# A change to a kernel

A Trainium2 kernel in raw Bass. Each change is traced through the code before it is run; then its result is given, and at the end why.

## The inputs

From the reference program:

~~~python
kernel_name = 'mk_gnn_preln_d1_gnn_r32_abf1c4'
~~~

The reference program's inputs, by name, type and shape:

~~~text
x: float32 [3125, 160]
src: int32 [53125]
dst: int32 [53125]
edge_attr_3: float32 [53125, 3]
edge_attr_64: float32 [53125, 64]
L0_gnn_W_skip0: float32 [64, 96]
L0_gnn_W_skip1: float32 [32, 32]
L0_gnn_W_nl0: float32 [64, 64]
L0_gnn_W_nl1: float32 [32, 32]
L0_gnn_W_fc1: float32 [64, 64]
L0_gnn_W_fc2: float32 [64, 224]
L0_gnn_W_out_s: float32 [96, 96]
L0_gnn_W_out_v: float32 [128, 32]
~~~

## The kernel

This version passes the check below. Parts that the changes do not touch are left out, as marked.

~~~python
from contextlib import ExitStack
import numpy as np
import concourse.bass as bass
from concourse import mybir
ALU = mybir.AluOpType
ACT = mybir.ActivationFunctionType
AXX = mybir.AxisListType.X
F32 = mybir.dt.float32
I32 = mybir.dt.int32
P = 128
N = 3125
E = 53125
S, V = 64, 32
F = S + 3 * V
FE = 64
NT = -(-N // P)
NPAD = NT * P
TILES = 416
HALF = TILES // 2
J = 4
GROUPS = TILES // J
BLOCKS = GROUPS // 2
UNROLL = 4
GE = J * P
SO = S + V
M = SO + 3 * V
TABLE_ROWS = NPAD + P
DOT, SC, VE, CR, G_END = 0, V, V + S, V + S + 3 * V, V + S + 6 * V
E_W1, E_V, E_END = V + S, V + 2 * S, V + 2 * S + 6 * V
CHUNKS = ((0, E_W1), (E_W1, E_V + 2 * V), (E_V + 2 * V, E_END))
ROWS = tuple(b - a for a, b in CHUNKS)
Q = M
OUTS = M + V
CH = 5
EPS = 1e-5
W_FC1 = 0
W_FC2 = W_FC1 + P
W_MA = W_FC2 + 2 * S + 3 * V
W_MB = W_MA + SO
W_MC = W_MB + 3 * V
W_NS = W_MC + 3 * V
W_NV = W_NS + SO + S
W_ID = W_NV + 6 * V
W_LT = W_ID + P
W_DUMP = W_LT + P
W_END = W_DUMP + 1
NFC2 = 2 * S + 3 * V
STEPS = NT // CH
SCALES = ((0, 1), (1, 3), (3, 5))
LAST = [slice(a, min(a + n, NT)) for a, n in ((0, 5), (5, 5), (10, 5), (15, 5), (20, 3), (23, 2))]
TABLES = 2
ZR = 7
ZERO_RUNS = [(a, min(a + ZR, TABLE_ROWS // P)) for a in range(0, TABLE_ROWS // P, ZR)]
EARLY_GROUPS = 2
LEAD, LAG = 3, 4
WARM_UP = 2
PEEL = 2
TAIL = 4
def valid(k, n):
    return not isinstance(k, int) or 0 <= k < n
def build_program(nc, x, wpack, edge_t, nodes_to, nodes_from, nodes_row, edge_vec, out):
    table = nc.dram_tensor("node_table", [NPAD, F], F32, kind="Internal").ap()
    sums = [nc.dram_tensor(f"sums_{j}", [TABLE_ROWS, M], F32, kind="Internal").ap() for j in range(TABLES)]
    with ExitStack() as ctx:
        def sb(name, shape, dt=F32):
            return ctx.enter_context(nc.sbuf_tensor(name, shape, dt))
        def ps(name, shape):
            return ctx.enter_context(nc.psum_tensor(name, shape, F32))
        def sem(name):
            return ctx.enter_context(nc.semaphore(name))
        w = sb("w", [P, W_END])
        ident = w[:, W_ID:W_ID + P]
        lower = w[:, W_LT:W_LT + P]
        x_sb = sb("x_sb", [P, NT, F])
        h_sb = sb("h_sb", [P, NT, F])
        node_out = sb("node_out", [P, NT, S + M + 3 * V])
        bn = sb("bn", [P, NT, 6])
        mean_var = sb("mean_var", [P, NT, 2])
        node_std = sb("node_std", [P, 5, NT])
        eps = sb("eps", [P, 2])
        hT = sb("hT", [P, NT, 2, P])
        zeros = sb("zeros", [P, ZR, M])
        rhat = sb("rhat", [P, TILES, 5])
        ef = sb("ef", [P, 2, GE])
        to_idx = sb("to_idx", [P, 2, 2 * J], I32)
        from_col = sb("from_col", [P, 2, 2 * J], I32)
        from_row = sb("from_row", [P, 2, 2 * GE], I32)
        hid = sb("hid", [P, 2, GE])
        rows = sb("rows", [P, UNROLL, J, G_END])
        products_space = sb("products_space", [P, 3 * J * 3 * V + 2 * J * E_END])
        crs = products_space[:, 0:3 * J * 3 * V].rearrange("p (n j f) -> p n j f", n=3, j=J)
        prod = products_space[:, 3 * J * 3 * V:].rearrange("p (k j f) -> p k j f", k=2, j=J)
# ... lines 93 to 95 left out
        same = sb("same", [P, 2, J, P])
        before = sb("before", [P, 2, J, P])
        key = sb("key", [P, 3, 2, J])
        to_add = sb("to_add", [P, UNROLL, J, M])
        add_idx = sb("add_idx", [P, UNROLL, J], I32)
        vec = msg[:, :, :, :].rearrange("p k j f -> p (k j f)")[:, 0:3 * TILES].rearrange("p (t i) -> p t i", i=3)
        vlen = to_add[:, :, :, :].rearrange("p u j m -> p (u j m)")[:, 0:5 * TILES].rearrange("p (k t) -> p k t", k=5)
        hid_ps = ps("hid_ps", [P, GE])
        w_ps = [ps(f"w_ps{k}", [P, GE]) for k in range(2)]
        t_ps = [ps(f"t_ps{k}", [P, GE]) for k in range(2)]
# ... lines 106 to 109 left out
        zero_set, zeroed, scaled = sem("zero_set"), sem("zeroed"), sem("scaled")
# ... lines 111 to 113 left out
        turned, turned_sb, projected, rows_ready, table_out, skip_out = (
            sem(n) for n in ("turned", "turned_sb", "projected", "rows_ready", "table_out", "skip_out"))
        sq_ready, len_ready, rhat_ready = (
            sem(n) for n in ("sq_ready", "len_ready", "rhat_ready"))
        features_in = [sem(f"features_in{k}") for k in range(2)]
        from_in = [sem(f"from_in{k}") for k in range(2)]
        to_in = [sem(f"to_in{k}") for k in range(2)]
        gathered = [sem(f"gathered{u}") for u in range(UNROLL)]
        products, crossed = sem("products"), sem("crossed")
        fc1_done, hid_ready, fc2_done, prod_ready = (
            sem(n) for n in ("fc1_done", "hid_ready", "fc2_done", "prod_ready"))
        prod_turned, pT_ready = sem("prod_turned"), sem("pT_ready")
        out_done, out_copied, radial_ready, msg_ready = (
            sem(n) for n in ("out_done", "out_copied", "radial_ready", "msg_ready"))
        same_ready, repeats_ready, idx_ready = sem("same_ready"), sem("repeats_ready"), sem("idx_ready")
        summed, sums_ready, passed = sem("summed"), sem("sums_ready"), sem("passed")
        added = [sem(f"added{j}") for j in range(J)]
        tables_in = [sem(f"tables_in{c}") for c in range(len(LAST))]
        total_ready, gate_ready, gated, out_ready, stored = (
            sem(n) for n in ("total_ready", "gate_ready", "gated", "out_ready", "stored"))
        x_d = x.rearrange("(p t) f -> p t f", t=NT)
        out_d = out.rearrange("(p t) f -> p t f", t=NT)
        table_d = table.rearrange("(p t) f -> p t f", t=NT)
        sums_d = [s[0:NPAD, :].rearrange("(p t) m -> p t m", t=NT) for s in sums]
        spent = node_out[:, :, :].rearrange("p t f -> p (t f)")
        spent_h = h_sb[:, :, :].rearrange("p t f -> p (t f)")
        size = TABLES * CH * M
        part = [flat[:, k * size:(k + 1) * size].rearrange("p (j t m) -> p j t m", j=TABLES, t=CH)
                for flat, k in ((spent, 0), (spent, 1), (spent, 2), (spent, 3), (spent_h, 0), (spent_h, 1))]
        gates = to_add[:, :, :, :].rearrange("p u j m -> p (u j m)")[:, 0:NT * SO].rearrange("p (t s) -> p t s", s=SO)
        def step_of(c):
            return slice(c * CH, (c + 1) * CH)
        block = ctx.enter_context(nc.Block())
        @block.sync
        def _(sp):
            for c in range(STEPS):
                sp.dma_start(x_sb[:, step_of(c), :], x_d[:, step_of(c), :]).then_inc(x_in[c], 16)
                if c == 0:
                    sp.dma_start(w[:], wpack).then_inc(w_in, 16)
                if c == 1:
                    sp.dma_start(vec, edge_vec).then_inc(vec_in, 16)
            def load_to(b, par, i):
                if valid(b - 2, BLOCKS):
                    sp.wait_ge(gathered[2 * par + 1], 16 * J * i)
                sp.dma_start(to_idx[:, par, :], nodes_to[:, bass.ds(b * 2 * J, 2 * J)]).then_inc(to_in[par], 16)
            def load_features(b, par):
                if valid(b - 2, BLOCKS):
                    sp.wait_ge(fc1_done, b - 1)
                sp.dma_start(ef[:, par, :], edge_t[:, bass.ds(b * GE, GE)]).then_inc(features_in[par], 16)
            def load_from(b, par):
                if valid(b - 2, BLOCKS):
                    sp.wait_ge(idx_ready, 2 * b - 2)
                sp.dma_start(from_col[:, par, :], nodes_from[:, bass.ds(b * 2 * J, 2 * J)]).then_inc(from_in[par], 16)
                sp.dma_start(from_row[:, par, :],
                             nodes_row[:, bass.ds(b * 2 * GE, 2 * GE)].partition_broadcast(P)
                             ).then_inc(from_in[par], 16)
            for b in range(2):
                load_to(b, b, 0)
                load_features(b, b)
            load_from(0, 0)
            sp.wait_ge(zero_set, 1)
            for a, e in ZERO_RUNS:
                sp.dma_start(sums[1].rearrange("(p t) m -> p t m", p=P)[:, a:e, :],
                             zeros[:, 0:e - a, :]).then_inc(zeroed, 16)
            sp.dma_start(sums[0][NPAD:TABLE_ROWS, :], zeros[:, 0, :]).then_inc(zeroed, 16)
            for c in range(STEPS):
                sp.wait_ge(rows_ready, (c + 1) * CH)
                sp.dma_start(table_d[:, step_of(c), :], node_out[:, step_of(c), SO:SO + F]).then_inc(table_out, 16)
                sp.dma_start(sums_d[0][:, step_of(c), 0:SO], node_out[:, step_of(c), 0:SO]).then_inc(skip_out, 16)
                sp.dma_start(sums_d[0][:, step_of(c), SO:M], node_out[:, step_of(c), SO + F:]).then_inc(skip_out, 16)
            load_to(2, 0, 1)
            load_features(2, 0)
            load_from(1, 1)
            load_to(3, 1, 1)
            load_features(3, 1)
            load_from(2, 0)
            with sp.Fori(2, BLOCKS // 2) as i:
                for par in range(2):
                    load_to(2 * i + par, par, i)
                    load_features(2 * i + par, par)
                    load_from(2 * i + par - 1, 1 - par)
            load_from(BLOCKS - 1, 1)
            def load_sums(c, j):
                n = LAST[c].stop - LAST[c].start
                sp.dma_start(part[c][:, j, 0:n], sums_d[j][:, LAST[c], :]).then_inc(tables_in[c], 16)
            for j in range(TABLES):
                sp.wait_ge(added[j], 16 * GROUPS)
                sp.wait_ge(added[j + 2], 16 * GROUPS)
                load_sums(0, j)
            for c in range(1, len(LAST)):
                for j in range(TABLES):
                    load_sums(c, j)
            for c, tt in enumerate(LAST):
                sp.wait_ge(out_ready, c + 1)
                sp.dma_start(out_d[:, tt, :], x_sb[:, tt, :]).then_inc(stored, 16)
            sp.wait_ge(stored, 16 * len(LAST))
        @block.gpsimd
        def _(pool):
# ... lines 212 to 215 left out
            ins.then_inc(sq_ready, 1)
            pool.wait_ge(sq_ready, 1)
            nc.gpsimd.tensor_tensor(vlen[:, 2, :], vlen[:, 2, :], vlen[:, 3, :], ALU.add).then_inc(sq_ready, 1)
            pool.wait_ge(sq_ready, 2)
            nc.gpsimd.tensor_tensor(vlen[:, 0, :], vlen[:, 2, :], vlen[:, 4, :], ALU.add).then_inc(sq_ready, 1)
            def tick():
                pool.sem_inc(passed, 1)
            def gather(g, u, j, i):
                if not valid(g, GROUPS):
                    return
                par, h = u // 2, u % 2
                if j == 0:
                    if h == 0:
                        pool.wait_ge(to_in[par], 16 * (i + 1))
                    if valid(g - UNROLL, GROUPS):
                        pool.wait_ge(prod_ready, 2 * (g - UNROLL) + 2)
                        tick()
                    else:
                        pool.wait_ge(table_out, 16 * STEPS)
                pool.indirect_dma_start(
                    rows[:, u, j, SC:CR], None, table,
                    bass.IndirectOffsetOnAxis(ap=to_idx[:, par, h * J + j:h * J + j + 1], axis=0),
                ).then_inc(gathered[u], 16)
            def scatter(g, u, j):
                if not valid(g, GROUPS):
                    return
                if j == 0:
                    pool.wait_ge(idx_ready, g + 1)
                if j % 2 == 0:
                    pool.wait_ge(sums_ready, 2 * g + 1 + j // 2)
                if j >= TABLES:
                    pool.wait_ge(added[j - TABLES], 16 * (g + 1))
                    tick()
                elif valid(g - 1, GROUPS):
                    pool.wait_ge(added[j + TABLES], 16 * g)
                    tick()
                else:
                    pool.wait_ge(zeroed, 16 * (len(ZERO_RUNS) + 1))
                    pool.wait_ge(skip_out, 16 * 2 * STEPS)
                pool.indirect_dma_start(
                    sums[j % TABLES], bass.IndirectOffsetOnAxis(ap=add_idx[:, u, j:j + 1], axis=0),
                    to_add[:, u, j, :], None, compute_op=ALU.add,
                ).then_inc(added[j], 16)
            def steps(i):
                for u in range(UNROLL):
                    g = UNROLL * i + u
                    for j in range(J):
                        gather(g + LEAD, (u + LEAD) % UNROLL, j, i + (u + LEAD) // UNROLL)
                        scatter(g - LAG, (u - LAG) % UNROLL, j)
            for u in range(LEAD):
                for j in range(J):
                    gather(u, u, j, 0)
            for i in range(PEEL):
                steps(i)
            with pool.Fori(PEEL, GROUPS // UNROLL - 1) as i:
                steps(i)
            steps(GROUPS // UNROLL - 1)
            for g in range(GROUPS - LAG, GROUPS):
                for j in range(J):
                    scatter(g, g % UNROLL, j)
        @block.tensor
        def _(pe):
            pe.wait_ge(w_in, 16)
# ... lines 279 to 366 left out
            def step(i, u):
                g = UNROLL * i + u
                u1, u2, u3 = (u - 1) % UNROLL, (u - 2) % UNROLL, (u - 3) % UNROLL
                turn(g - 1, u1, 0)
                fc2(g, u, 0, 2 * i + u // 2)
                outputs(g - 2, u2, 0)
                turn(g - 1, u1, 1)
                fc2(g, u, 1, 2 * i + u // 2)
                merge(g - 3, u3, 0)
                outputs(g - 2, u2, 1)
                turn(g - 1, u1, 2)
                if u % 2 == 1:
                    fc1(2 * i + u // 2 + 1, (u // 2 + 1) % 2, i + u // 3)
                merge(g - 3, u3, 1)
# ... lines 381 to 389 left out
        def _(act):
# ... lines 391 to 398 left out
            def copy_node(t):
                act.wait_ge(turned, t + 1)
                nc.scalar.activation(hT[0:3 * V, t, :, :],
                                     t_ps[t % 2][0:3 * V, 0:2 * P].rearrange("p (a b) -> p a b", a=2),
                                     ACT.Copy).then_inc(turned_sb, 1)
            def copy_products(t):
                act.wait_ge(projected, t + 1)
                nc.scalar.activation(node_out[:, t, :], (o_ps + w_ps)[t % 4][:, 0:SO + S + 6 * V], ACT.Copy,
                                     scale=node_std[:, 1, t:t + 1]).then_inc(rows_ready, 1)
# ... lines 408 to 421 left out
            def hidden(b, par):
                if not valid(b, BLOCKS):
                    return
                act.wait_ge(fc1_done, b + 1)
                if valid(b - 2, BLOCKS):
                    act.wait_ge(fc2_done, 4 * b - 4)
                nc.scalar.activation(hid[:, par, :], hid_ps[:], ACT.Relu).then_inc(hid_ready, 1)
            def copy_turned(g, u, c):
                if not valid(g, GROUPS):
                    return
                act.wait_ge(prod_turned, 3 * g + c + 1)
                if valid(g - 2, GROUPS):
                    act.wait_ge(out_done, 2 * g - 2)
                nc.scalar.activation(pT[c][u % 2][:], t_ps[(3 * u + c) % 2][0:ROWS[c], :],
                                     ACT.Copy).then_inc(pT_ready, 1)
            def copy_outputs(g, u, m):
                if not valid(g, GROUPS):
                    return
                act.wait_ge(out_done, 2 * g + m + 1)
                if valid(g - 2, GROUPS):
                    act.wait_ge(summed, 2 * g + m - 3)
                nc.scalar.activation(msg[:, u % 2, 2 * m:2 * m + 2, :],
                                     o_ps[m][:, 0:2 * OUTS].rearrange("p (q o) -> p q o", q=2),
                                     ACT.Copy).then_inc(out_copied, 1)
            def collect(g, u, m):
                if not valid(g, GROUPS):
                    return
                act.wait_ge(summed, 2 * g + m + 1)
                if valid(g - UNROLL, GROUPS):
                    for j in (2 * m, 2 * m + 1):
                        act.wait_ge(added[j], 16 * (g - UNROLL + 1))
                nc.scalar.activation(to_add[:, u, 2 * m:2 * m + 2, :],
                                     d_ps[:, 0:2 * M].rearrange("p (q o) -> p q o", q=2),
                                     ACT.Copy).then_inc(sums_ready, 1)
            def step(i, u):
                g = UNROLL * i + u
                u1, u2, u3 = (u - 1) % UNROLL, (u - 2) % UNROLL, (u - 3) % UNROLL
                copy_turned(g - 1, u1, 0)
                copy_outputs(g - 2, u2, 0)
                copy_turned(g - 1, u1, 1)
                collect(g - 3, u3, 0)
                copy_outputs(g - 2, u2, 1)
                copy_turned(g - 1, u1, 2)
                if u % 2 == 1:
                    hidden(2 * i + u // 2 + 1, (u // 2 + 1) % 2)
                collect(g - 3, u3, 1)
            hidden(0, 0)
            for u in range(UNROLL * PEEL):
                step(u // UNROLL, u % UNROLL)
            with act.Fori(PEEL, GROUPS // UNROLL - 1) as i:
                for u in range(UNROLL):
                    step(i, u)
            for u in range(UNROLL + TAIL - 1):
                step(GROUPS // UNROLL - 1 + u // UNROLL, u % UNROLL)
            for c, tt in enumerate(LAST):
                act.wait_ge(total_ready, c + 1)
                nc.scalar.activation(gates[:, tt, :], part[c][:, 0, 0:tt.stop - tt.start, 0:SO],
                                     ACT.Sigmoid).then_inc(gate_ready, 1)
        @block.vector
        def _(dve):
# ... lines 482 to 492 left out
            def small_at(n):
                count[0] += n
                return count[0]
# ... lines 496 to 540 left out
            def vecs(ap, n):
                return ap.rearrange("p j (i k) -> p j i k", i=n)
            def unit(g, a, n):
                return rhat[:, bass.ds(g * J, J), a:a + n].unsqueeze(3).broadcast_to([P, J, n, V])
            def cross_products(g, u, i):
                if not valid(g, GROUPS):
                    return
                dve.wait_ge(gathered[u], 16 * J * (i + 1))
                if valid(g - 1, GROUPS):
                    dve.wait_ge(crossed, g)
                for dst, i0, n, v0, r0 in ((0, 0, 2, 1, 2), (0, 2, 1, 0, 1), (1, 0, 1, 2, 1), (1, 1, 2, 0, 2),
                                           (2, 0, 3, 0, 0)):
                    ins = nc.vector.tensor_tensor(
                        vecs(crs[:, dst, :, i0 * V:(i0 + n) * V], n),
                        vecs(rows[:, u, :, VE + v0 * V:VE + (v0 + n) * V], n),
                        unit(g, r0, n), ALU.mult)
                ins.then_inc(products, 1)
            def cross_sums(g, u):
                if not valid(g, GROUPS):
                    return
                dve.wait_ge(products, g + 1)
                nc.vector.tensor_tensor(rows[:, u, :, CR:G_END], crs[:, 0], crs[:, 1], ALU.subtract)
                nc.vector.tensor_reduce(rows[:, u, :, DOT:SC], crs[:, 2].rearrange("p j (i k) -> p j k i", i=3),
                                        AXX, ALU.add).then_inc(crossed, 1)
            def edge_products(g, u, m):
                if not valid(g, GROUPS):
                    return
                dve.wait_ge(fc2_done, 2 * g + m + 1)
                if m == 0:
                    dve.wait_ge(crossed, g + 1)
                    if valid(g - 2, GROUPS):
                        dve.wait_ge(prod_turned, 3 * g - 3)
                jj = slice(2 * m, 2 * m + 2)
                we = w_ps[m][:, 0:2 * NFC2].rearrange("p (q n) -> p q n", q=2)
                gr, pr = rows[:, u, jj], prod[:, u % 2, jj]
                nc.vector.tensor_tensor(pr[:, :, 0:E_W1], we[:, :, 0:E_W1], gr[:, :, DOT:VE], ALU.mult)
                nc.vector.tensor_tensor(pr[:, :, E_W1:E_V], we[:, :, E_W1:E_V], gr[:, :, SC:VE], ALU.mult)
                for n, (a, b) in enumerate(((VE, CR), (CR, G_END))):
                    ins = nc.vector.tensor_tensor(
                        vecs(pr[:, :, E_V + 3 * V * n:E_V + 3 * V * (n + 1)], 3),
                        we[:, :, E_V + V * n:E_V + V * (n + 1)].unsqueeze(2).broadcast_to([P, 2, 3, V]),
                        vecs(gr[:, :, a:b], 3), ALU.mult)
                ins.then_inc(prod_ready, 1)
            def radial_part(g, u, m):
                if not valid(g, GROUPS):
                    return
                dve.wait_ge(out_copied, 2 * g + m + 1)
                if valid(g - 1, GROUPS):
                    dve.wait_ge(msg_ready, 2 * g + m - 1)
                nc.vector.tensor_tensor(
                    radial[:, m].rearrange("p q (i k) -> p q i k", i=3),
                    msg[:, u % 2, 2 * m:2 * m + 2, Q:OUTS].unsqueeze(2).broadcast_to([P, 2, 3, V]),
                    rhat[:, bass.ds(g * J + 2 * m, 2), 2:5].unsqueeze(3).broadcast_to([P, 2, 3, V]),
                    ALU.mult).then_inc(radial_ready, 1)
            def vectors(g, u, m):
                if not valid(g, GROUPS):
                    return
                dve.wait_ge(radial_ready, 2 * g + m + 1)
                vm = msg[:, u % 2, 2 * m:2 * m + 2, SO:M]
                nc.vector.tensor_tensor(vm, vm, radial[:, m], ALU.add).then_inc(msg_ready, 1)
            def same_nodes(g, u, i):
                if not valid(g, GROUPS):
                    return
                par, h, k = u // 2, u % 2, u % 2
                dve.wait_ge(from_in[par], 32 * (i + 1))
                if valid(g - 2, GROUPS):
                    dve.wait_ge(summed, 2 * g - 2)
                    dve.wait_ge(idx_ready, g - 1)
                for j in range(J):
                    row = from_row[:, par, (h * J + j) * P:(h * J + j + 1) * P]
                    col = from_col[:, par, h * J + j:h * J + j + 1]
                    nc.vector.tensor_scalar(same[:, k, j, :], row, col, None, ALU.is_equal)
                    nc.vector.scalar_tensor_tensor(before[:, k, j, :], row, col, lower, ALU.is_equal, ALU.mult,
                                                   accum_out=key[:, 0, k, j:j + 1])
                nc.vector.tensor_scalar(key[:, 1, k, :], from_col[:, par, h * J:(h + 1) * J], -1.0,
                                        w[:, W_DUMP:W_DUMP + 1], ALU.mult, ALU.add).then_inc(same_ready, 1)
            def repeats(g, u):
                if not valid(g, GROUPS):
                    return
                k = u % 2
                dve.wait_ge(same_ready, g + 1)
                nc.vector.scalar_tensor_tensor(key[:, 2, k, :], key[:, 0, k, :], 0.5, key[:, 1, k, :],
                                               ALU.is_gt, ALU.mult).then_inc(repeats_ready, 1)
            def rows_to_add(g, u):
                if not valid(g, GROUPS):
                    return
                par, h, k = u // 2, u % 2, u % 2
                dve.wait_ge(repeats_ready, g + 1)
                if valid(g - UNROLL, GROUPS):
                    for j in range(J):
                        dve.wait_ge(added[j], 16 * (g - UNROLL + 1))
                nc.vector.tensor_tensor(add_idx[:, u, :], key[:, 2, k, :], from_col[:, par, h * J:(h + 1) * J],
                                        ALU.add).then_inc(idx_ready, 1)
            def step(i, u):
                g = UNROLL * i + u
                u2 = (u - 2) % UNROLL
                nx, ni = (u + 1) % UNROLL, i + (u + 1) // UNROLL
                cross_products(g + 1, nx, ni)
                edge_products(g, u, 0)
                radial_part(g - 2, u2, 0)
                cross_sums(g + 1, nx)
                edge_products(g, u, 1)
                vectors(g - 2, u2, 0)
                early = isinstance(g, int) and g - 2 < EARLY_GROUPS
                if not early:
                    same_nodes(g - 2, u2, i - (1 if u < 2 else 0))
                radial_part(g - 2, u2, 1)
                if not early:
                    repeats(g - 2, u2)
                vectors(g - 2, u2, 1)
                if not early:
                    rows_to_add(g - 2, u2)
            for g in range(EARLY_GROUPS):
                same_nodes(g, g, 0)
                repeats(g, g)
                rows_to_add(g, g)
            cross_products(0, 0, 0)
            cross_sums(0, 0)
            for u in range(UNROLL * PEEL):
                step(u // UNROLL, u % UNROLL)
            with dve.Fori(PEEL, GROUPS // UNROLL - 1) as i:
                for u in range(UNROLL):
                    step(i, u)
            for u in range(UNROLL + TAIL - 2):
                step(GROUPS // UNROLL - 1 + u // UNROLL, u % UNROLL)
            def total(c, tt):
                pc = part[c][:, :, 0:tt.stop - tt.start]
                dve.wait_ge(tables_in[c], 16 * TABLES)
                nc.vector.tensor_tensor(pc[:, 0], pc[:, 0], pc[:, 1], ALU.add).then_inc(total_ready, 1)
            def finish(c, tt):
                n = tt.stop - tt.start
                pc, gt, xt = part[c][:, 0, 0:n], gates[:, tt, :], x_sb[:, tt, :]
                dve.wait_ge(gate_ready, c + 1)
                nc.vector.tensor_tensor(pc[:, :, 0:S], pc[:, :, 0:S], gt[:, :, 0:S], ALU.mult)
                vm = pc[:, :, SO:M].rearrange("p t (i k) -> p t i k", i=3)
                nc.vector.tensor_tensor(vm, vm, gt[:, :, S:SO].unsqueeze(2).broadcast_to([P, n, 3, V]),
                                        ALU.mult).then_inc(gated, 1)
                dve.wait_ge(gated, c + 1)
                nc.vector.tensor_tensor(xt[:, :, 0:S], xt[:, :, 0:S], pc[:, :, 0:S], ALU.add)
                xv = xt[:, :, S:F].rearrange("p t (k i) -> p t i k", i=3)
                nc.vector.tensor_tensor(xv[:, :, 0:2], xv[:, :, 0:2], vm[:, :, 1:3], ALU.add)
                nc.vector.tensor_tensor(xv[:, :, 2], xv[:, :, 2], vm[:, :, 0], ALU.add).then_inc(out_ready, 1)
            for c, tt in enumerate(LAST):
                total(c, tt)
                if c >= 1:
                    finish(c - 1, LAST[c - 1])
            finish(len(LAST) - 1, LAST[-1])
def pack_weights(skip0, skip1, nl0, nl1, fc1, fc2, out_s, out_v):
    w = np.zeros((P, W_END), np.float32)
    def put(r, c, a):
        w[r:r + a.shape[0], c:c + a.shape[1]] = a
# ... lines 692 to 710 left out
    put(0, W_ID, np.eye(P, dtype=np.float32))
# ... lines 712 to 714 left out
def kernel(x, src, dst, edge_attr_3, edge_attr_64, L0_gnn_W_skip0, L0_gnn_W_skip1, L0_gnn_W_nl0, L0_gnn_W_nl1,
# ... lines 716 to 718 left out
    def padded(a, n, fill=0):
        a = np.asarray(a)
        rest = np.full((n - a.shape[0],) + a.shape[1:], fill, a.dtype)
        return np.concatenate([a, rest])
    def in_blocks(a):
        tiles = padded(a, TILES * P, 1 if a.ndim == 2 else 0).reshape(2, BLOCKS, J, P, -1)
        return np.ascontiguousarray(tiles.transpose(1, 0, 2, 3, 4)).reshape(TILES, P, -1)
# ... lines 726 to 740 left out
    aps = {n: nc.dram_tensor(n, a.shape, mybir.dt.from_np(a.dtype), kind="ExternalInput").ap()
           for n, a in arrays.items()}
    out = nc.dram_tensor("out", (NPAD, F), F32, kind="ExternalOutput").ap()
# ... lines 744 to 747 left out
~~~

## The check

Each version is built for the chip and then run in the instruction-level simulator with its race detector on. The run must end, and the outputs must be finite and agree with the reference within bounds. A version can fail by a data race, a semaphore race, a deadlock, NaN or inf, wrong values, a read of memory that it has not written, or a refusal by the build. The simulator fills memory that was never written with NaN and refuses most reads of bytes that still belong to an earlier tile.

## Change 1, to the kernel above

~~~diff
--- before.py
+++ after.py
@@ -21,6 +21,7 @@
 GROUPS = TILES // J
 BLOCKS = GROUPS // 2
 UNROLL = 4
+RING = 8
 GE = J * P
 SO = S + V
 M = SO + 3 * V
@@ -48,14 +49,26 @@
 STEPS = NT // CH
 SCALES = ((0, 1), (1, 3), (3, 5))
 LAST = [slice(a, min(a + n, NT)) for a, n in ((0, 5), (5, 5), (10, 5), (15, 5), (20, 3), (23, 2))]
-TABLES = 2
+TABLES = 3
 ZR = 7
 ZERO_RUNS = [(a, min(a + ZR, TABLE_ROWS // P)) for a in range(0, TABLE_ROWS // P, ZR)]
 EARLY_GROUPS = 2
-LEAD, LAG = 3, 4
+AHEAD = 6
+SKEW = 3
+LOOP = RING // 2
 WARM_UP = 2
 PEEL = 2
 TAIL = 4
+PER_BLOCK = [len(range(t, 2 * J, TABLES)) for t in range(TABLES)]
+DRAIN = BLOCKS - AHEAD
+def table_of(b, p):
+    turn = 2 * (b - DRAIN) if isinstance(b, int) and b > DRAIN else 0
+    return (p + turn) % TABLES
+def scattered(t, b, p):
+    if isinstance(b, int) and b > DRAIN:
+        return PER_BLOCK[t] * DRAIN + sum(table_of(k, q) == t for k in range(DRAIN, b + 1)
+                                          for q in range(2 * J if k < b else p))
+    return PER_BLOCK[t] * b + sum(q % TABLES == t for q in range(p))
 def valid(k, n):
     return not isinstance(k, int) or 0 <= k < n
 def build_program(nc, x, wpack, edge_t, nodes_to, nodes_from, nodes_row, edge_vec, out):
@@ -73,7 +86,8 @@
         lower = w[:, W_LT:W_LT + P]
         x_sb = sb("x_sb", [P, NT, F])
         h_sb = sb("h_sb", [P, NT, F])
-        node_out = sb("node_out", [P, NT, S + M + 3 * V])
+        spare = sb("spare", [P, max(NT * (S + M + 3 * V), UNROLL * J * (G_END + M))])
+        node_out = spare[:, 0:NT * (S + M + 3 * V)].rearrange("p (t f) -> p t f", t=NT)
         bn = sb("bn", [P, NT, 6])
         mean_var = sb("mean_var", [P, NT, 2])
         node_std = sb("node_std", [P, 5, NT])
@@ -82,11 +96,13 @@
         zeros = sb("zeros", [P, ZR, M])
         rhat = sb("rhat", [P, TILES, 5])
         ef = sb("ef", [P, 2, GE])
-        to_idx = sb("to_idx", [P, 2, 2 * J], I32)
+        to_idx = sb("to_idx", [P, LOOP, 2 * J], I32)
         from_col = sb("from_col", [P, 2, 2 * J], I32)
         from_row = sb("from_row", [P, 2, 2 * GE], I32)
         hid = sb("hid", [P, 2, GE])
-        rows = sb("rows", [P, UNROLL, J, G_END])
+        rows_0 = sb("rows_0", [P, UNROLL, J, G_END])
+        rows_1 = spare[:, 0:UNROLL * J * G_END].rearrange("p (u j f) -> p u j f", u=UNROLL, j=J)
+        rows = [(rows_0, rows_1)[r // UNROLL][:, r % UNROLL] for r in range(RING)]
         products_space = sb("products_space", [P, 3 * J * 3 * V + 2 * J * E_END])
         crs = products_space[:, 0:3 * J * 3 * V].rearrange("p (n j f) -> p n j f", n=3, j=J)
         prod = products_space[:, 3 * J * 3 * V:].rearrange("p (k j f) -> p k j f", k=2, j=J)
@@ -96,10 +112,13 @@
         same = sb("same", [P, 2, J, P])
         before = sb("before", [P, 2, J, P])
         key = sb("key", [P, 3, 2, J])
-        to_add = sb("to_add", [P, UNROLL, J, M])
-        add_idx = sb("add_idx", [P, UNROLL, J], I32)
+        to_add_0 = sb("to_add_0", [P, UNROLL, J, M])
+        to_add_1 = spare[:, UNROLL * J * G_END:UNROLL * J * (G_END + M)].rearrange(
+            "p (u j m) -> p u j m", u=UNROLL, j=J)
+        to_add = [(to_add_0, to_add_1)[r // UNROLL][:, r % UNROLL] for r in range(RING)]
+        add_idx = sb("add_idx", [P, RING, J], I32)
         vec = msg[:, :, :, :].rearrange("p k j f -> p (k j f)")[:, 0:3 * TILES].rearrange("p (t i) -> p t i", i=3)
-        vlen = to_add[:, :, :, :].rearrange("p u j m -> p (u j m)")[:, 0:5 * TILES].rearrange("p (k t) -> p k t", k=5)
+        vlen = to_add_0[:, :, :, :].rearrange("p u j m -> p (u j m)")[:, 0:5 * TILES].rearrange("p (k t) -> p k t", k=5)
         hid_ps = ps("hid_ps", [P, GE])
         w_ps = [ps(f"w_ps{k}", [P, GE]) for k in range(2)]
         t_ps = [ps(f"t_ps{k}", [P, GE]) for k in range(2)]
@@ -117,8 +136,8 @@
             sem(n) for n in ("sq_ready", "len_ready", "rhat_ready"))
         features_in = [sem(f"features_in{k}") for k in range(2)]
         from_in = [sem(f"from_in{k}") for k in range(2)]
-        to_in = [sem(f"to_in{k}") for k in range(2)]
-        gathered = [sem(f"gathered{u}") for u in range(UNROLL)]
+        to_in = [sem(f"to_in{k}") for k in range(LOOP)]
+        gathered = [sem(f"gathered{r}") for r in range(RING)]
         products, crossed = sem("products"), sem("crossed")
         fc1_done, hid_ready, fc2_done, prod_ready = (
             sem(n) for n in ("fc1_done", "hid_ready", "fc2_done", "prod_ready"))
@@ -127,20 +146,24 @@
             sem(n) for n in ("out_done", "out_copied", "radial_ready", "msg_ready"))
         same_ready, repeats_ready, idx_ready = sem("same_ready"), sem("repeats_ready"), sem("idx_ready")
         summed, sums_ready, passed = sem("summed"), sem("sums_ready"), sem("passed")
-        added = [sem(f"added{j}") for j in range(J)]
+        added = [sem(f"added{t}") for t in range(TABLES)]
         tables_in = [sem(f"tables_in{c}") for c in range(len(LAST))]
-        total_ready, gate_ready, gated, out_ready, stored = (
-            sem(n) for n in ("total_ready", "gate_ready", "gated", "out_ready", "stored"))
+        half_ready, total_ready, gate_ready, gated, out_ready, stored = (
+            sem(n) for n in ("half_ready", "total_ready", "gate_ready", "gated", "out_ready", "stored"))
         x_d = x.rearrange("(p t) f -> p t f", t=NT)
         out_d = out.rearrange("(p t) f -> p t f", t=NT)
         table_d = table.rearrange("(p t) f -> p t f", t=NT)
         sums_d = [s[0:NPAD, :].rearrange("(p t) m -> p t m", t=NT) for s in sums]
-        spent = node_out[:, :, :].rearrange("p t f -> p (t f)")
         spent_h = h_sb[:, :, :].rearrange("p t f -> p (t f)")
+        spent_t = hT[:, :, :, :].rearrange("p t a n -> p (t a n)")
         size = TABLES * CH * M
         part = [flat[:, k * size:(k + 1) * size].rearrange("p (j t m) -> p j t m", j=TABLES, t=CH)
-                for flat, k in ((spent, 0), (spent, 1), (spent, 2), (spent, 3), (spent_h, 0), (spent_h, 1))]
-        gates = to_add[:, :, :, :].rearrange("p u j m -> p (u j m)")[:, 0:NT * SO].rearrange("p (t s) -> p t s", s=SO)
+                for flat, k in ((spare, 0), (spare, 1), (spare, 2), (spent_h, 0), (spent_t, 0), (spent_t, 1))]
+        gates = to_add_0[:, :, :, :].rearrange("p u j m -> p (u j m)")[:, 0:NT * SO].rearrange("p (t s) -> p t s", s=SO)
+        def landed(b, u, j):
+            p = u % 2 * J + j
+            t = table_of(b, p)
+            return t, 16 * scattered(t, b, p + 1)
         def step_of(c):
             return slice(c * CH, (c + 1) * CH)
         block = ctx.enter_context(nc.Block())
@@ -152,10 +175,11 @@
                     sp.dma_start(w[:], wpack).then_inc(w_in, 16)
                 if c == 1:
                     sp.dma_start(vec, edge_vec).then_inc(vec_in, 16)
-            def load_to(b, par, i):
-                if valid(b - 2, BLOCKS):
-                    sp.wait_ge(gathered[2 * par + 1], 16 * J * i)
-                sp.dma_start(to_idx[:, par, :], nodes_to[:, bass.ds(b * 2 * J, 2 * J)]).then_inc(to_in[par], 16)
+            def load_to(b, v, i):
+                if valid(b - LOOP, BLOCKS):
+                    sp.wait_ge(gathered[2 * v], 16 * J * i)
+                    sp.wait_ge(gathered[2 * v + 1], 16 * J * i)
+                sp.dma_start(to_idx[:, v, :], nodes_to[:, bass.ds(b * 2 * J, 2 * J)]).then_inc(to_in[v], 16)
             def load_features(b, par):
                 if valid(b - 2, BLOCKS):
                     sp.wait_ge(fc1_done, b - 1)
@@ -171,34 +195,40 @@
                 load_to(b, b, 0)
                 load_features(b, b)
             load_from(0, 0)
+            load_to(2, 2, 0)
+            load_to(3, 3, 0)
             sp.wait_ge(zero_set, 1)
-            for a, e in ZERO_RUNS:
-                sp.dma_start(sums[1].rearrange("(p t) m -> p t m", p=P)[:, a:e, :],
-                             zeros[:, 0:e - a, :]).then_inc(zeroed, 16)
+            def clear(t):
+                for a, e in ZERO_RUNS:
+                    sp.dma_start(sums[t].rearrange("(p t) m -> p t m", p=P)[:, a:e, :],
+                                 zeros[:, 0:e - a, :]).then_inc(zeroed, 16)
+            clear(1)
             sp.dma_start(sums[0][NPAD:TABLE_ROWS, :], zeros[:, 0, :]).then_inc(zeroed, 16)
             for c in range(STEPS):
                 sp.wait_ge(rows_ready, (c + 1) * CH)
                 sp.dma_start(table_d[:, step_of(c), :], node_out[:, step_of(c), SO:SO + F]).then_inc(table_out, 16)
                 sp.dma_start(sums_d[0][:, step_of(c), 0:SO], node_out[:, step_of(c), 0:SO]).then_inc(skip_out, 16)
                 sp.dma_start(sums_d[0][:, step_of(c), SO:M], node_out[:, step_of(c), SO + F:]).then_inc(skip_out, 16)
-            load_to(2, 0, 1)
-            load_features(2, 0)
-            load_from(1, 1)
-            load_to(3, 1, 1)
-            load_features(3, 1)
-            load_from(2, 0)
-            with sp.Fori(2, BLOCKS // 2) as i:
-                for par in range(2):
-                    load_to(2 * i + par, par, i)
-                    load_features(2 * i + par, par)
-                    load_from(2 * i + par - 1, 1 - par)
-            load_from(BLOCKS - 1, 1)
+            clear(2)
+            for b in range(LOOP):
+                load_from(b + 1, (b + 1) % 2)
+                load_features(b + 2, b % 2)
+                load_to(b + LOOP, b, 1)
+            with sp.Fori(1, BLOCKS // LOOP - 1) as i:
+                for v in range(LOOP):
+                    load_from(LOOP * i + v + 1, (v + 1) % 2)
+                    load_features(LOOP * i + v + 2, v % 2)
+                    load_to(LOOP * i + v + LOOP, v, i + 1)
+            for b in range(BLOCKS - LOOP, BLOCKS):
+                if b + 1 < BLOCKS:
+                    load_from(b + 1, (b + 1) % 2)
+                if b + 2 < BLOCKS:
+                    load_features(b + 2, b % 2)
             def load_sums(c, j):
                 n = LAST[c].stop - LAST[c].start
                 sp.dma_start(part[c][:, j, 0:n], sums_d[j][:, LAST[c], :]).then_inc(tables_in[c], 16)
             for j in range(TABLES):
-                sp.wait_ge(added[j], 16 * GROUPS)
-                sp.wait_ge(added[j + 2], 16 * GROUPS)
+                sp.wait_ge(added[j], 16 * scattered(j, BLOCKS - 1, 2 * J))
                 load_sums(0, j)
             for c in range(1, len(LAST)):
                 for j in range(TABLES):
@@ -220,59 +250,51 @@
             nc.gpsimd.tensor_tensor(vlen[:, 0, :], vlen[:, 2, :], vlen[:, 4, :], ALU.add).then_inc(sq_ready, 1)
             def tick():
                 pool.sem_inc(passed, 1)
-            def gather(g, u, j, i):
-                if not valid(g, GROUPS):
-                    return
-                par, h = u // 2, u % 2
-                if j == 0:
-                    if h == 0:
-                        pool.wait_ge(to_in[par], 16 * (i + 1))
-                    if valid(g - UNROLL, GROUPS):
-                        pool.wait_ge(prod_ready, 2 * (g - UNROLL) + 2)
+            def gathers(b, v, i):
+                pool.wait_ge(to_in[v], 16 * (i + 1))
+                for h in range(2):
+                    if valid(b - LOOP, BLOCKS):
+                        pool.wait_ge(prod_ready, 4 * (b - LOOP) + 2 * h + 2)
                         tick()
-                    else:
+                    elif b == 0 and h == 0:
                         pool.wait_ge(table_out, 16 * STEPS)
-                pool.indirect_dma_start(
-                    rows[:, u, j, SC:CR], None, table,
-                    bass.IndirectOffsetOnAxis(ap=to_idx[:, par, h * J + j:h * J + j + 1], axis=0),
-                ).then_inc(gathered[u], 16)
-            def scatter(g, u, j):
-                if not valid(g, GROUPS):
-                    return
-                if j == 0:
-                    pool.wait_ge(idx_ready, g + 1)
-                if j % 2 == 0:
-                    pool.wait_ge(sums_ready, 2 * g + 1 + j // 2)
-                if j >= TABLES:
-                    pool.wait_ge(added[j - TABLES], 16 * (g + 1))
-                    tick()
-                elif valid(g - 1, GROUPS):
-                    pool.wait_ge(added[j + TABLES], 16 * g)
-                    tick()
-                else:
-                    pool.wait_ge(zeroed, 16 * (len(ZERO_RUNS) + 1))
-                    pool.wait_ge(skip_out, 16 * 2 * STEPS)
-                pool.indirect_dma_start(
-                    sums[j % TABLES], bass.IndirectOffsetOnAxis(ap=add_idx[:, u, j:j + 1], axis=0),
-                    to_add[:, u, j, :], None, compute_op=ALU.add,
-                ).then_inc(added[j], 16)
-            def steps(i):
-                for u in range(UNROLL):
-                    g = UNROLL * i + u
+                    elif b == UNROLL // 2 and h == 0:
+                        pool.wait_ge(skip_out, 16 * 2 * STEPS)
                     for j in range(J):
-                        gather(g + LEAD, (u + LEAD) % UNROLL, j, i + (u + LEAD) // UNROLL)
-                        scatter(g - LAG, (u - LAG) % UNROLL, j)
-            for u in range(LEAD):
-                for j in range(J):
-                    gather(u, u, j, 0)
-            for i in range(PEEL):
-                steps(i)
-            with pool.Fori(PEEL, GROUPS // UNROLL - 1) as i:
-                steps(i)
-            steps(GROUPS // UNROLL - 1)
-            for g in range(GROUPS - LAG, GROUPS):
-                for j in range(J):
-                    scatter(g, g % UNROLL, j)
+                        pool.indirect_dma_start(
+                            rows[2 * v + h][:, j, SC:CR], None, table,
+                            bass.IndirectOffsetOnAxis(ap=to_idx[:, v, h * J + j:h * J + j + 1], axis=0),
+                        ).then_inc(gathered[2 * v + h], 16)
+            def scatters(b, v):
+                for h in range(2):
+                    pool.wait_ge(idx_ready, 2 * b + h + 1)
+                    for j in range(J):
+                        p = h * J + j
+                        t = table_of(b, p)
+                        if j % 2 == 0:
+                            pool.wait_ge(sums_ready, 4 * b + 2 * h + 1 + j // 2)
+                        if isinstance(b, int) and scattered(t, b, p) == 0:
+                            pool.wait_ge(zeroed, 16 * (2 * len(ZERO_RUNS) + 1))
+                        else:
+                            pool.wait_ge(added[t], 16 * scattered(t, b, p))
+                            tick()
+                        pool.indirect_dma_start(
+                            sums[t], bass.IndirectOffsetOnAxis(ap=add_idx[:, 2 * v + h, j:j + 1], axis=0),
+                            to_add[2 * v + h][:, j, :], None, compute_op=ALU.add,
+                        ).then_inc(added[t], 16)
+            for b in range(AHEAD):
+                gathers(b, b % LOOP, b // LOOP)
+            for b in range(LOOP):
+                gathers(b + AHEAD, (b + AHEAD) % LOOP, (b + AHEAD) // LOOP)
+                scatters(b, b)
+            with pool.Fori(1, (BLOCKS - AHEAD) // LOOP) as i:
+                for v in range(LOOP):
+                    gathers(LOOP * i + v + AHEAD, (v + AHEAD) % LOOP, i + (v + AHEAD) // LOOP)
+                    scatters(LOOP * i + v, v)
+            for b in range((BLOCKS - AHEAD) // LOOP * LOOP, BLOCKS):
+                if b + AHEAD < BLOCKS:
+                    gathers(b + AHEAD, (b + AHEAD) % LOOP, (b + AHEAD) // LOOP)
+                scatters(b, b % LOOP)
         @block.tensor
         def _(pe):
             pe.wait_ge(w_in, 16)
@@ -443,36 +465,38 @@
                 nc.scalar.activation(msg[:, u % 2, 2 * m:2 * m + 2, :],
                                      o_ps[m][:, 0:2 * OUTS].rearrange("p (q o) -> p q o", q=2),
                                      ACT.Copy).then_inc(out_copied, 1)
-            def collect(g, u, m):
+            def collect(g, u, m, b):
                 if not valid(g, GROUPS):
                     return
                 act.wait_ge(summed, 2 * g + m + 1)
-                if valid(g - UNROLL, GROUPS):
+                if valid(g - RING, GROUPS):
                     for j in (2 * m, 2 * m + 1):
-                        act.wait_ge(added[j], 16 * (g - UNROLL + 1))
-                nc.scalar.activation(to_add[:, u, 2 * m:2 * m + 2, :],
+                        t, n = landed(b - LOOP, u, j)
+                        act.wait_ge(added[t], n)
+                nc.scalar.activation(to_add[u][:, 2 * m:2 * m + 2, :],
                                      d_ps[:, 0:2 * M].rearrange("p (q o) -> p q o", q=2),
                                      ACT.Copy).then_inc(sums_ready, 1)
             def step(i, u):
-                g = UNROLL * i + u
-                u1, u2, u3 = (u - 1) % UNROLL, (u - 2) % UNROLL, (u - 3) % UNROLL
+                g = RING * i + u
+                u1, u2, u3 = (u - 1) % RING, (u - 2) % RING, (u - 3) % RING
+                b3 = LOOP * i + (u - 3) // 2
                 copy_turned(g - 1, u1, 0)
                 copy_outputs(g - 2, u2, 0)
                 copy_turned(g - 1, u1, 1)
-                collect(g - 3, u3, 0)
+                collect(g - 3, u3, 0, b3)
                 copy_outputs(g - 2, u2, 1)
                 copy_turned(g - 1, u1, 2)
                 if u % 2 == 1:
-                    hidden(2 * i + u // 2 + 1, (u // 2 + 1) % 2)
-                collect(g - 3, u3, 1)
+                    hidden(LOOP * i + u // 2 + 1, (u // 2 + 1) % 2)
+                collect(g - 3, u3, 1, b3)
             hidden(0, 0)
-            for u in range(UNROLL * PEEL):
-                step(u // UNROLL, u % UNROLL)
-            with act.Fori(PEEL, GROUPS // UNROLL - 1) as i:
-                for u in range(UNROLL):
+            for u in range(RING + SKEW):
+                step(0, u)
+            with act.Fori(1, GROUPS // RING - 1) as i:
+                for u in range(SKEW, RING + SKEW):
                     step(i, u)
-            for u in range(UNROLL + TAIL - 1):
-                step(GROUPS // UNROLL - 1 + u // UNROLL, u % UNROLL)
+            for u in range(SKEW, RING + TAIL - 1):
+                step(GROUPS // RING - 1, u)
             for c, tt in enumerate(LAST):
                 act.wait_ge(total_ready, c + 1)
                 nc.scalar.activation(gates[:, tt, :], part[c][:, 0, 0:tt.stop - tt.start, 0:SO],
@@ -552,15 +576,15 @@
                                            (2, 0, 3, 0, 0)):
                     ins = nc.vector.tensor_tensor(
                         vecs(crs[:, dst, :, i0 * V:(i0 + n) * V], n),
-                        vecs(rows[:, u, :, VE + v0 * V:VE + (v0 + n) * V], n),
+                        vecs(rows[u][:, :, VE + v0 * V:VE + (v0 + n) * V], n),
                         unit(g, r0, n), ALU.mult)
                 ins.then_inc(products, 1)
             def cross_sums(g, u):
                 if not valid(g, GROUPS):
                     return
                 dve.wait_ge(products, g + 1)
-                nc.vector.tensor_tensor(rows[:, u, :, CR:G_END], crs[:, 0], crs[:, 1], ALU.subtract)
-                nc.vector.tensor_reduce(rows[:, u, :, DOT:SC], crs[:, 2].rearrange("p j (i k) -> p j k i", i=3),
+                nc.vector.tensor_tensor(rows[u][:, :, CR:G_END], crs[:, 0], crs[:, 1], ALU.subtract)
+                nc.vector.tensor_reduce(rows[u][:, :, DOT:SC], crs[:, 2].rearrange("p j (i k) -> p j k i", i=3),
                                         AXX, ALU.add).then_inc(crossed, 1)
             def edge_products(g, u, m):
                 if not valid(g, GROUPS):
@@ -572,7 +596,7 @@
                         dve.wait_ge(prod_turned, 3 * g - 3)
                 jj = slice(2 * m, 2 * m + 2)
                 we = w_ps[m][:, 0:2 * NFC2].rearrange("p (q n) -> p q n", q=2)
-                gr, pr = rows[:, u, jj], prod[:, u % 2, jj]
+                gr, pr = rows[u][:, jj], prod[:, u % 2, jj]
                 nc.vector.tensor_tensor(pr[:, :, 0:E_W1], we[:, :, 0:E_W1], gr[:, :, DOT:VE], ALU.mult)
                 nc.vector.tensor_tensor(pr[:, :, E_W1:E_V], we[:, :, E_W1:E_V], gr[:, :, SC:VE], ALU.mult)
                 for n, (a, b) in enumerate(((VE, CR), (CR, G_END))):
@@ -601,8 +625,8 @@
             def same_nodes(g, u, i):
                 if not valid(g, GROUPS):
                     return
-                par, h, k = u // 2, u % 2, u % 2
-                dve.wait_ge(from_in[par], 32 * (i + 1))
+                par, h, k = u // 2 % 2, u % 2, u % 2
+                dve.wait_ge(from_in[par], 32 * (2 * i + u // 4 + 1))
                 if valid(g - 2, GROUPS):
                     dve.wait_ge(summed, 2 * g - 2)
                     dve.wait_ge(idx_ready, g - 1)
@@ -621,52 +645,57 @@
                 dve.wait_ge(same_ready, g + 1)
                 nc.vector.scalar_tensor_tensor(key[:, 2, k, :], key[:, 0, k, :], 0.5, key[:, 1, k, :],
                                                ALU.is_gt, ALU.mult).then_inc(repeats_ready, 1)
-            def rows_to_add(g, u):
-                if not valid(g, GROUPS):
-                    return
-                par, h, k = u // 2, u % 2, u % 2
+            def rows_to_add(g, u, b):
+                if not valid(g, GROUPS):
+                    return
+                par, h, k = u // 2 % 2, u % 2, u % 2
                 dve.wait_ge(repeats_ready, g + 1)
-                if valid(g - UNROLL, GROUPS):
-                    for j in range(J):
-                        dve.wait_ge(added[j], 16 * (g - UNROLL + 1))
+                if valid(g - RING, GROUPS):
+                    for j in range(J - TABLES, J):
+                        t, n = landed(b - LOOP, u, j)
+                        dve.wait_ge(added[t], n)
                 nc.vector.tensor_tensor(add_idx[:, u, :], key[:, 2, k, :], from_col[:, par, h * J:(h + 1) * J],
                                         ALU.add).then_inc(idx_ready, 1)
             def step(i, u):
-                g = UNROLL * i + u
-                u2 = (u - 2) % UNROLL
-                nx, ni = (u + 1) % UNROLL, i + (u + 1) // UNROLL
+                g = RING * i + u
+                u2 = (u - 2) % RING
+                nx, ni = (u + 1) % RING, i + (u + 1) // RING
                 cross_products(g + 1, nx, ni)
-                edge_products(g, u, 0)
+                edge_products(g, u % RING, 0)
                 radial_part(g - 2, u2, 0)
                 cross_sums(g + 1, nx)
-                edge_products(g, u, 1)
+                edge_products(g, u % RING, 1)
                 vectors(g - 2, u2, 0)
                 early = isinstance(g, int) and g - 2 < EARLY_GROUPS
                 if not early:
-                    same_nodes(g - 2, u2, i - (1 if u < 2 else 0))
+                    same_nodes(g - 2, u2, i + (u - 2) // RING)
                 radial_part(g - 2, u2, 1)
                 if not early:
                     repeats(g - 2, u2)
                 vectors(g - 2, u2, 1)
                 if not early:
-                    rows_to_add(g - 2, u2)
+                    rows_to_add(g - 2, u2, LOOP * i + (u - 2) // 2)
             for g in range(EARLY_GROUPS):
                 same_nodes(g, g, 0)
                 repeats(g, g)
-                rows_to_add(g, g)
+                rows_to_add(g, g, g // 2)
             cross_products(0, 0, 0)
             cross_sums(0, 0)
-            for u in range(UNROLL * PEEL):
-                step(u // UNROLL, u % UNROLL)
-            with dve.Fori(PEEL, GROUPS // UNROLL - 1) as i:
-                for u in range(UNROLL):
+            for u in range(RING + SKEW):
+                step(0, u)
+            with dve.Fori(1, GROUPS // RING - 1) as i:
+                for u in range(SKEW, RING + SKEW):
                     step(i, u)
-            for u in range(UNROLL + TAIL - 2):
-                step(GROUPS // UNROLL - 1 + u // UNROLL, u % UNROLL)
+            for u in range(SKEW, RING + TAIL - 2):
+                step(GROUPS // RING - 1, u)
             def total(c, tt):
                 pc = part[c][:, :, 0:tt.stop - tt.start]
                 dve.wait_ge(tables_in[c], 16 * TABLES)
-                nc.vector.tensor_tensor(pc[:, 0], pc[:, 0], pc[:, 1], ALU.add).then_inc(total_ready, 1)
+                nc.vector.tensor_tensor(pc[:, 0], pc[:, 0], pc[:, 1], ALU.add).then_inc(half_ready, 1)
+            def total_3(c, tt):
+                pc = part[c][:, :, 0:tt.stop - tt.start]
+                dve.wait_ge(half_ready, c + 1)
+                nc.vector.tensor_tensor(pc[:, 0], pc[:, 0], pc[:, 2], ALU.add).then_inc(total_ready, 1)
             def finish(c, tt):
                 n = tt.stop - tt.start
                 pc, gt, xt = part[c][:, 0, 0:n], gates[:, tt, :], x_sb[:, tt, :]
@@ -682,6 +711,7 @@
                 nc.vector.tensor_tensor(xv[:, :, 2], xv[:, :, 2], vm[:, :, 0], ALU.add).then_inc(out_ready, 1)
             for c, tt in enumerate(LAST):
                 total(c, tt)
+                total_3(c, tt)
                 if c >= 1:
                     finish(c - 1, LAST[c - 1])
             finish(len(LAST) - 1, LAST[-1])
~~~

### Trace

1. The hunks in order.
- Constants: RING=8, TABLES=3, AHEAD=6, LOOP=4, and helpers `table_of`, `scattered`.
- `spare` replaces `node_out` and also holds `rows_1` and `to_add_1`; `to_idx`, `add_idx` and two semaphore lists grow.
- `added` becomes one per table; `half_ready` is new; `part` moves partly to `hT`.
- SP: loads re-ordered, `clear(2)` added. Pool: block-wise `gathers` and `scatters`.
- ACT and DVE: loops of eight groups with a skew of three, new `landed` waits, third-table addition.

2. Sizes. With F=160, M=192, SO=96, G_END=288, `node_out` is 25*352=8800 words. `rows_1` is 4608 and `to_add_1` 3072, together 7680, so `spare` stays 8800. A part is 3*5*192=2880; three fill 8640 of `spare`, one fits in `h_sb` (4000), two make 5760 in `hT` (6400). `gates` needs 2400 of 3072. SBUF growth is 64 bytes for `to_idx` and 64 for `add_idx` per partition. Six more semaphores are added.

3. Can a gather write `rows_1` while `node_out` is still being stored? Blocks 0 and 1 use rows 0..3, in `rows_0`. Block 2 is first in `rows_1`, and before it stands `pool.wait_ge(skip_out, 16 * 2 * STEPS)`; `table_out` was waited for at block 0. Both are full counts. `to_add_1` is first written by `collect` of group 4, which follows `summed` of that group and so its gather. Closed.

4. Table counts. PER_BLOCK is [3, 3, 2]. Block 0 uses tables 0,1,2,0,1,2,0,1; block 1 starts again at 0. For symbolic b, p=3 waits for `added[0]` at 16*(3b+1), exactly the previous scatter into table 0. DRAIN=46: block 46 has turn 0, block 47 turn 2, continuing the rotation after eight slots. Tables 0, 1 and 2 end at 138+16=154, 138+16=154 and 92+16=108, summing to 416. Each wait demands every earlier scatter into that table, so accumulates into one table never overlap, as the Trainium skill's DMA page demands of accumulating DMAs. Only one is in flight per `added[t]`, so its count has no mixed partial increments.

5. First scatters. p=0,1,2 of block 0 have count 0 and wait for `zeroed` at 16*(2*4+1)=144. TABLE_ROWS/128=26 gives four runs per clear; two clears and the dump rows give nine DMAs. `sums[0]` receives its skip rows before, by step 3's wait. All three tables are initialized.

6. Pool trips. Gathers 0..5 come first, then 6..9 with scatters 0..3. The Fori runs i=1..10: gathers 10..49, scatters 4..43. The tail covers scatters 44..51 with gathers 50 and 51. No symbolic scatter block exceeds DRAIN. Gather b waits for `prod_ready` at 4(b-4)+2h+2, both halves of the previous owner's group; correct for eight row slots.

7. SP trips. First loads fill `to_idx` 0..3, then 4..7. Fori i=1..11 loads to-blocks 8..51, from-blocks 5..48, features 6..49; the tail finishes from-blocks 49..51 and features 50..51. At i=1, `gathered[2*v]` and its sibling must reach 128, two rounds. The slot is free then, and the next round cannot increment before this load arrives.

8. Is there a cycle? Gather b+6 needs SP iteration b+2, where `load_from(b+3)` waits for `idx_ready` 2b+4, that is group 2b+3 at DVE step 2b+5. That step needs gathers to group 2b+6, block b+3, already issued. Its `rows_to_add(2b+3)` waits for scatters of group 2b-5, block b-3; scatters to b-1 are issued. `same_nodes` wants `summed` to group 2b+1, whose collects need block b-4 or so. `load_features(b+4)` wants `fc1_done` b+3, reached by PE at step 2b+3 if the left-out fc1 increments once per block. Gather b+6 itself wants `prod_ready` of groups 2b+4 and 2b+5, the same step. At b=0 no `added` wait exists yet. `scatters(b)` then wants `sums_ready` of group 2b+1, at ACT step 2b+4, behind gathers already issued. No cycle in the printed lines.

9. ACT trips. `step(0, u)` for u=0..10 covers g=0..10; the Fori i=1..11 with u=3..10 covers 11..98; the tail u=3..10 at i=12 covers 99..106. `collect` at g=11 handles group 8, b3=4, and waits for block 0's tiles through `landed(0, 0, j)`. At the tail b=51 looks at block 47 as an int, using the rotated table. In the loop b-4 is at most 43. `hidden` runs blocks 1..5, 6..49, 50, 51; 52 is rejected by `valid`.

10. DVE trips cover the same ranges, ending at 105. `same_nodes` for group 8 waits for `from_in[0]` at 32*3, blocks 0, 2 and 4; group 4 waits for 64. `cross_products` at u=10 takes slot 3, round i+1, matching 8i+11.

11. Does `rows_to_add` wait too little with `range(J - TABLES, J)`, j=1..3? j=0 and j=3 share a table, since their positions differ by three, and j=3's count includes j=0. All four readers of `add_idx` are covered.

12. The finish. `load_sums(0, 0)` starts once table 0 is complete while other tables may still scatter. It writes spare words 0..960, in `rows_1`, not `to_add_1` (from 4608). Table 0's last scatter is block 51, p=5, which needs group 103's merged sums, after DVE's row reads. Parts 1 and 2, over `to_add_1`, load only after all three `added` waits. `hT` is dead once every row was gathered, its projection having fed `table_out`.

13. Summation. `total` waits for 48, adds part 1 and increments `half_ready`; `total_3` waits for `half_ready` at c+1, so the read after write on one engine has its semaphore. ACT takes the final `total_ready`. All operands are SBUF with equal shapes.

14. turn, outputs, merge, fc1, fc2 and the early stages are partly left out; the printed diff leaves their bodies untouched, and their tile parities survive since RING is even. The riskiest access is the gather into `rows_1` over `node_out`, closed by the `skip_out` wait at block 2. No fault was found, so the forecast is that the version passes, with residual doubt for the unseen parts.

Verdict before the run: it passes the check (chance of passing: 87 in 100).

### Result

The version passed the check. It also gave the right result on a Trainium2 chip.

## Why change 1 passed

A near version failed with a data race:

~~~text
RaceCondition: Single-core race (core 0)
WRITE(add_idx) without proper synchronization with prior op READ(add_idx) that updates added1 to 2272, but this WRITE only waited on added1 >= 2256.
Prior Instruction I-1464 :  PL DMACopy out=[dt.float32@sums_1_set:[[192, 3328], [1, 192]]] in=[dt.float32@spare_set+6528:[[8800, 128], [1, 192]], dt.int32@add_idx_set+26:[[32, 128], [1, 1]], R[Pool_last_index_1462]] queue=qPoolDynamic mode=Copy oob_is_err=True cce_op=AluOpType.add single_packet=False ant_dge_precooked=False  update:S[added1]+=16
[cut]
~~~

From that version to this one:

~~~diff
--- before.py
+++ after.py
@@ -161,7 +161,8 @@
                 for flat, k in ((spare, 0), (spare, 1), (spare, 2), (spent_h, 0), (spent_t, 0), (spent_t, 1))]
         gates = to_add_0[:, :, :, :].rearrange("p u j m -> p (u j m)")[:, 0:NT * SO].rearrange("p (t s) -> p t s", s=SO)
-        def landed(r, j):
-            p = r % 2 * J + j
-            return p % TABLES, p
+        def landed(b, u, j):
+            p = u % 2 * J + j
+            t = table_of(b, p)
+            return t, 16 * scattered(t, b, p + 1)
         def step_of(c):
             return slice(c * CH, (c + 1) * CH)
@@ -471,6 +472,6 @@
                 if valid(g - RING, GROUPS):
                     for j in (2 * m, 2 * m + 1):
-                        t, p = landed(u, j)
-                        act.wait_ge(added[t], 16 * scattered(t, b - LOOP, p + 1))
+                        t, n = landed(b - LOOP, u, j)
+                        act.wait_ge(added[t], n)
                 nc.scalar.activation(to_add[u][:, 2 * m:2 * m + 2, :],
                                      d_ps[:, 0:2 * M].rearrange("p (q o) -> p q o", q=2),
@@ -652,6 +653,6 @@
                 if valid(g - RING, GROUPS):
                     for j in range(J - TABLES, J):
-                        t, p = landed(u, j)
-                        dve.wait_ge(added[t], 16 * scattered(t, b - LOOP, p + 1))
+                        t, n = landed(b - LOOP, u, j)
+                        dve.wait_ge(added[t], n)
                 nc.vector.tensor_tensor(add_idx[:, u, :], key[:, 2, k, :], from_col[:, par, h * J:(h + 1) * J],
                                         ALU.add).then_inc(idx_ready, 1)
~~~

The near version broke in the drain, where the table rotation stops restarting each block. Slot 6 of `add_idx` is reused by group 102 (block 51) after group 94 (block 47). `table_of(47, 2)` gives (2+2)%3 = 1, so group 94's j=2 scatter brings `added1` to 138+3+1 = 142 increments, 2272. The passing `landed` takes `t = table_of(b, p)` and `16 * scattered(t, b, p + 1)`, hence waits for 2272.

The near version took `p % TABLES`. For p=1 it waited on table 1 at 138+3 = 141, 2256, the value in the message. Its p=2 wait went to table 2 at 95 (1520) and its p=3 wait to table 0 at 142 (2272); nothing covered j=2's scatter, nor j=3's at table 2's 96th (1536).

The message names that scatter: `add_idx_set+26` is 6*4+2, and `spare_set+6528` is 4608+(2*4+2)*192, slot 6, j=2. The writer is `rows_to_add`. The `collect` hunk carried the same wrong table for `to_add`; the message does not name it.

The rule is from code and message: before overwriting a scatter's operand here, wait, directly or through another engine that has waited, for at least the count that scatter itself produces, on the semaphore it increments. Up to block 46 the turn is 0 and both formulas agree.

The trace in hindsight. The forecast was right. Steps 4, 9 and 11 decided it: the totals 154, 154 and 108 sum to 416; the tail at b=51 consults block 47 as an int "using the rotated table"; and j=1..3 cover all four readers, because j=0 and j=3 share a table. The near version broke in the waits of steps 9 and 11, for want of the rotated table; the totals of step 4 are the same in both versions, since `table_of` and `scattered` do not differ. Step 14 ranked the `rows_1` gather as the riskiest access instead. Step 8 rested on the left-out `fc1`, step 12 on left-out PE bodies for the order of the row reads. The pass settles the deadlock doubt of step 8 for this schedule, and the chip run gave right values.

To carry over. When the assignment of work to semaphores changes near the end of a loop, recompute every reuse wait with the same mapping the producer used there, and test the first slot reused after the change (here block 47 reused by block 51).
